# A change to a kernel

A Trainium2 kernel in raw Bass. Each change is traced through the code before it is run; then its result is given, and at the end why.

## The inputs

From the reference program:

~~~python
kernel_name = 'mk_gnn_resnorm_d1_gnn_r32_950bf6'
~~~

The reference program's inputs, by name, type and shape:

~~~text
x: float32 [50000, 128]
src: int32 [50000]
dst: int32 [50000]
edge_attr_3: float32 [50000, 3]
edge_weight: float32 [50000]
L0_gnn_W_up0: float32 [32, 32]
L0_gnn_W_up1: float32 [32, 32]
L0_gnn_mlp_w0: float32 [8, 64]
L0_gnn_mlp_b0: float32 [64]
L0_gnn_mlp_w1: float32 [64, 64]
L0_gnn_mlp_b1: float32 [64]
L0_gnn_mlp_w2: float32 [64, 128]
L0_gnn_mlp_b2: float32 [128]
L0_gnn_W_out0: float32 [64, 32]
L0_gnn_W_out1: float32 [64, 32]
~~~

## The kernel

This version passes the check below. Parts that the changes do not touch are left out, as marked.

~~~python
from contextlib import ExitStack
import concourse.bass as bass
from concourse import mybir
from concourse.alu_op_type import AluOpType as ALU
F32 = mybir.dt.float32
I32 = mybir.dt.int32
ACT = mybir.ActivationFunctionType
AX_X = mybir.AxisListType.X
P = 128
N = 50000
E = 50000
D = 128
MUL = 32
NB = 8
# ... lines 15 to 39 stand in the diff
            return ctx.enter_context(nc.sbuf_tensor(name, shape, dt))
        def psum(name, shape):
            return ctx.enter_context(nc.psum_tensor(name, shape, F32))
        def sem(name):
# ... lines 44 to 66 stand in the diff
        norm = sb("norm", [P, TILES])
        len_all = sb("len_all", [P, TILES])
        len_clip = sb("len_clip", [P, TILES])
        basis_all = sb("basis_all", [P, TILES, NB])
        index_now = sb("index_now", [P, 2, 2, G], I32)
        sender = sb("sender", [P, 2, G, D])
        basis = sb("basis", [P, 2, G * NB])
        dst_now = sb("dst_now", [P, 2, G])
# ... lines 75 to 81 left out
        rowf = sb("rowf", [P, 2, G])
        wts = sb("wts", [P, 2, G, D])
        mid = sb("mid", [P, 2, G, MIDW])
        proj = sb("proj", [P, 2, G, 3 * MUL])
# ... lines 86 to 104 stand in the diff
        ps_wts = psum("ps_wts", [P, G, D])
# ... lines 106 to 117 stand in the diff
        weights = sem("weights")
        zeroed = sem("zeroed")
        index_in = sem("index_in")
        pool_staged = sem("pool_staged")
        pool_passed = sem("pool_passed")
        gathered = [sem(f"gathered{b}") for b in range(2)]
        basis_staged = sem("basis_staged")
# ... lines 125 to 137 left out
        dve_step = sem("dve_step")
        dve_step_dot = sem("dve_step_dot")
        wts_ready = sem("wts_ready")
        mid_ready = sem("mid_ready")
        sum_ps = [sem(f"sum_ps{r}") for r in range(2)]
        sum_ready = [sem(f"sum_ready{r}") for r in range(2)]
# ... lines 144 to 160 stand in the diff
            a = a.unsqueeze(axis)
# ... lines 162 to 226 stand in the diff
                               base=0, pattern=[[-1, P]], channel_multiplier=1).then_inc(consts, 1)
            pool.affine_select(out=earlier[:, :], in_=earlier[:, :], compare_op=ALU.is_gt, fill=0.0,
                               base=0, pattern=[[-1, P]], channel_multiplier=1).then_inc(consts, 1)
            def stage(s, b, gathers=True, scatters=True, reused=True):
                if reused:
                    pool.wait_ge(gathered[b], 8 * G * ((min(s, UNITS) if isinstance(s, int) else s) - b))
                if scatters:
                    pool.wait_ge(rows_ready, s - LAG + 1)
# ... lines 235 to 242 stand in the diff
                if scatters:
                    pool.wait_ge(msg_ready, v + 1)
                pool.sem_inc(pool_passed, 1)
                for i in range(G):
                    if gathers:
                        pool.indirect_dma_start(sender[:, b, i, :], None, x,
# ... lines 249 to 264 stand in the diff
                        stage(s + 1, 1 - b, **following)
            pool.wait_ge(index_in, 1)
            stage(0, 0, scatters=False, reused=False)
# ... lines 268 to 306 stand in the diff
                pe.wait_ge(basis_staged, u + 1)
                if k >= 1:
                    pe.wait_ge(hid1_ready, u)
                pe.transpose(ps_hid[0:G * NB, 2, :], basis[:, b, :], ident[:, :]).then_inc(basisT_ps, 1)
                if k >= 1:
                    pe.wait_ge(same_ready, u)
                for i in range(G):
                    mm = pe.transpose(ps_dst[:, i, :], dst_now[:, b, i:i + 1].broadcast_to([P, P]), ident[:, :])
                mm.then_inc(dst_ps, 1)
# ... lines 316 to 318 left out
                for i in range(G):
                    mm = pe.transpose(ps_sT[:, P * i:P * (i + 1)], sender[:, b, i, :], ident[:, :])
                mm.then_inc(senderT_ps, 1)
            def hidden0(u, k):
                b = k % 2
                pe.wait_ge(basisT_ready, u + 1)
                for q in range(2):
                    mm = pe.matmul(ps_hid[:, q, :], mlp0[:, q, :], basisT[:, b, :], start=True, stop=True)
# ... lines 327 to 368 left out
            def unit(u, k, tail=False):
                if not tail:
                    turn(u, k)
                    hidden0(u, k)
                    project_up(u, k)
                    hidden1(u, k)
                if k >= 1:
                    sums(u - 1, k - 1, 0)
                if not tail:
                    radial(u, k)
                if k >= 1:
                    sums(u - 1, k - 1, 1)
                    project_out(u - 1, k - 1)
            for u in range(2):
                unit(u, u)
            with pe.Fori(1, UNITS // 2) as j:
                for k in range(2):
                    unit(2 * j + k, 4 + k)
            unit(UNITS, UNITS, tail=True)
# ... lines 388 to 402 stand in the diff
                rows = up_raw[MUL + c:MUL + c + 3 * (MUL - 1) + 1:3, MUL * (c + 1):MUL * (c + 2)]
                act.dma_start(rows, W_up1).then_inc(loaded, 16)
            for i in range(G):
                act.dma_start(mlp0[NB * i:NB * (i + 1), i // 2, HID * (i % 2):HID * (i % 2 + 1)], w0
                             ).then_inc(loaded, 16)
            for s in range(2):
                half = slice(HID * s, HID * (s + 1))
                act.dma_start(mlp1[half, half], w1).then_inc(loaded, 16)
                act.dma_start(mlp2[half, s, :], w2).then_inc(loaded, 16)
# ... lines 412 to 422 stand in the diff
            act.activation(basis_all[:, :, :], basis_all[:, :, :], ACT.Square, scale=float(NB - 1)
                           ).then_inc(act_pre, 1)
            act.wait_ge(act_pre, 2)
            act.activation(basis_all[:, :, :], basis_all[:, :, :], ACT.Exp, scale=-0.5).then_inc(act_pre, 1)
# ... lines 427 to 429 left out
            for k in range(4):
                for h in range(2):
                    rows = slice(MUL * k, MUL * (k + 1))
                    y = 3 ** 0.5 if k == 2 or (k == 0 and h == 1) else 1.0
                    mm = act.mul(outw[rows, h, :], out_raw[rows, h, :], by * y)
                mm.then_inc(weights, 1)
# ... lines 436 to 442 stand in the diff
                act.copy(sumT[:, b, 2 * r:2 * r + 2, :, :], ps_sum[r][:, :, :, :]).then_inc(sum_ready[r], 1)
            def msg_out(v, k):
                b = k % 2
                act.wait_ge(msg_ps, v + 1)
                if k >= 2:
                    for i in range(2, G):
                        act.wait_ge(scattered[b][i], 8 * (v - b))
                act.copy(msg[:, b, :, 0:MUL], ps_msg[:, :, 0:MUL])
                act.copy(msg[:, b, :, MUL:D].rearrange("p i (k c) -> p i c k", c=3),
                         ps_msg[:, :, MUL:D].rearrange("p i (c k) -> p i c k", c=3)).then_inc(msg_ready, 1)
            def unit(u, k, tail=False, last=False):
                b = k % 2
                if not tail:
                    act.wait_ge(basisT_ps, u + 1)
                    act.copy(basisT[:, b, :], ps_hid[0:G * NB, 2, :]).then_inc(basisT_ready, 1)
                    act.wait_ge(senderT_ps, u + 1)
                    act.copy(senderT[:, b, :], ps_sT[:, :]).then_inc(senderT_ready, 1)
                    if not last:
                        stage(u + 2, k)
                    act.wait_ge(hid0_ps, u + 1)
                    act.activation(hid0[:, b, :], ps_hid[:, 0:2, :].rearrange("p q e -> p (q e)"), ACT.Silu,
                                   bias=bias0[:, :]).then_inc(hid0_ready, 1)
                if not tail:
                    act.wait_ge(hid1_ps, u + 1)
                    act.activation(hid1[:, b, :], ps_hid[:, 2:4, :].rearrange("p q e -> p (q e)"), ACT.Silu,
                                   bias=bias1[:, :]).then_inc(hid1_ready, 1)
                if k >= 1:
# ... lines 470 to 521 stand in the diff
            dve.reciprocal(norm[:, :], norm[:, :]).then_inc(dve_pre, 1)
            dve.wait_ge(dve_pre, 7)
            dve.tensor_tensor(vec_all[:, :, :], vec_all[:, :, :], wide(norm[:, :], 2, 3), ALU.mult
                              ).then_inc(dve_pre, 1)
            dve.wait_ge(act_pre, 3)
            dve.tensor_tensor(basis_all[:, :, :], basis_all[:, :, :], wide(len_all[:, :], 2, NB), ALU.mult
                              ).then_inc(prepared, 1)
            dve.wait_ge(dve_pre, 8)
# ... lines 530 to 536 stand in the diff
                dve.tensor_tensor(same[:, b, :, :], ps_dst[:, :, :], wide(dst_col, 2, P), ALU.is_equal
                                  ).then_inc(same_ready, 1)
                dve.wait_ge(same_ready, u + 1)
                for i in range(G):
# ... lines 541 to 547 stand in the diff
                dve.wait_ge(dve_step, 5 * u + 3)
                dve.tensor_tensor(index[:, bass.ds(u + LAG, 1), 1, :].rearrange("p s i -> p (s i)"), rowf[:, b, :],
                                  dst_col, ALU.add).then_inc(rows_ready, 1)
            def products(u, k):
# ... lines 552 to 558 left out
                dve.tensor_tensor(w, ps_wts[:, :, :], wide(bias2[:, :], 1, G), ALU.add).then_inc(wts_ready, 1)
# ... lines 560 to 563 left out
                dve.tensor_tensor(md[:, :, 8 * MUL:9 * MUL], w[:, :, MUL:2 * MUL], s, ALU.mult
                                  ).then_inc(dve_step, 1)
                dve.tensor_tensor(pairs[:, :, 1:4, MUL:2 * MUL], v, wide(w[:, :, 2 * MUL:3 * MUL], 2, 3), ALU.mult)
                dve.wait_ge(dve_step, 5 * u + 5)
                dve.tensor_reduce(dot[:, b, :, :], pj.rearrange("p i c k -> p i k c"), AX_X, ALU.add
                                  ).then_inc(dve_step_dot, 1)
                dve.tensor_tensor(pairs[:, :, 1:4, 0:MUL], wide(md[:, :, 8 * MUL:9 * MUL], 2, 3), wide(y, 3, MUL),
                                  ALU.mult)
                dve.wait_ge(dve_step_dot, u + 1)
                dve.tensor_tensor(md[:, :, MUL:2 * MUL], w[:, :, 3 * MUL:D], dot[:, b, :, :], ALU.mult
                                  ).then_inc(mid_ready, 1)
# ... lines 575 to 619 stand in the diff
def kernel(**inputs):
    import numpy as _np
# ... lines 622 to 634 left out
~~~

## The check

Each version is built for the chip and then run in the instruction-level simulator with its race detector on. The run must end, and the outputs must be finite and agree with the reference within bounds. A version can fail by a data race, a semaphore race, a deadlock, NaN or inf, wrong values, a read of memory that it has not written, or a refusal by the build. The simulator fills memory that was never written with NaN and refuses most reads of bytes that still belong to an earlier tile.

## Change 1, to the kernel above

~~~diff
--- before.py
+++ after.py
@@ -15,25 +15,29 @@
 HID = 64
 AVG = 16.0
 EPS = 1e-5
-PITCH = -(-E // P)
-LAST = E - (P - 1) * PITCH
 G = 4
-UNITS = -(-PITCH // G)
-UNITS += UNITS % 2
+ROWE = G * P
+UNITS = -(-E // ROWE)
+FULL = E // ROWE
 TILES = UNITS * G
+PAIRS = UNITS // 2
 LAG = 4
-LONE = 10
+DELAY = 5
+SPARE = 3 * P
 MIDW = 9 * MUL
 ROWS = 13
 CHUNK = P * ROWS
 CHUNKS = N // CHUNK
 REST = N - CHUNKS * CHUNK
-ZCOLS = 2500
-PIECES = N * D // (P * ZCOLS)
-assert LONE % 2 == 0 and LAG % 2 == 0 and UNITS > LONE + LAG
-assert N * D % (P * ZCOLS) == 0 and PIECES % 2 == 0 and CHUNKS % 2 == 0 and REST <= P
+PIECE = 2500
+PIECES = N // PIECE
+ROUNDS = 3
+SSTEPS = 7 + 3 * ROUNDS
+RSQRT_BITS = float(0x5f3759df)
+assert UNITS % 2 == 0 and LAG % 2 == 0 and UNITS <= P and FULL == UNITS - 1 and FULL >= 96
+assert CHUNKS % 2 == 0 and N % PIECE == 0 and REST <= P
 def bass_gnn(nc, x, src, dst, edge_vec, edge_len, W_up0, W_up1, w0, b0, w1, b1, w2, b2, W_out0, W_out1, out):
-    acc = [nc.dram_tensor(f"acc{m}", (N + P, D), F32, kind="Internal").ap() for m in range(2)]
+    acc = nc.dram_tensor("acc", (N + SPARE, D), F32, kind="Internal").ap()
     ctx = ExitStack()
     with ctx:
         def sb(name, shape, dt=F32):
@@ -44,23 +48,47 @@
             return ctx.enter_context(nc.semaphore(name))
         ident = sb("ident", [P, P])
         earlier = sb("earlier", [P, P])
-        dump_row = sb("dump_row", [P, TILES], I32)
-        dump_rowf = sb("dump_rowf", [P, G])
-        zeros = sb("zeros", [P, ZCOLS])
+        dump_row = sb("dump_row", [P, 2], I32)
+        dump_rowf = sb("dump_rowf", [P, 2])
+        zeros = sb("zeros", [P, SPARE // P, D])
         centers = sb("centers", [P, NB])
         up_raw = sb("up_raw", [P, D])
         up = sb("up", [P, D])
         mlp0 = sb("mlp0", [G * NB, 2, 2 * HID])
         mlp1 = sb("mlp1", [2 * HID, 2 * HID])
         mlp2 = sb("mlp2", [2 * HID, 2, D])
+        start = sb("start", [HID, 2])
         bias0 = sb("bias0", [2 * HID, 1])
         bias1 = sb("bias1", [2 * HID, 1])
         bias2 = sb("bias2", [P, D])
         out_raw = sb("out_raw", [P, 2, 2 * MUL])
         outw = sb("outw", [P, 2, 2 * MUL])
-        src_all = sb("src_all", [P, TILES], I32)
-        dst_int = sb("dst_int", [P, TILES], I32)
-        dst_all = sb("dst_all", [P, TILES])
+        src_raw = sb("src_raw", [UNITS, G, P], I32)
+        dst_raw = sb("dst_raw", [UNITS, G, P], I32)
+        src_rawf = sb("src_rawf", [UNITS, G, P])
+        dst_rawf = sb("dst_rawf", [UNITS, G, P])
+        len_raw = sb("len_raw", [UNITS, G, P])
+        vec_raw = sb("vec_raw", [UNITS, G, P, 3])
+        low_raw = sb("low_raw", [UNITS, G])
+        high_raw = sb("high_raw", [UNITS, G])
+        low = sb("low", [1, UNITS, G])
+        high = sb("high", [1, UNITS, G])
+        meet = sb("meet", [1, TILES])
+        meet_too = sb("meet_too", [1, TILES])
+        piece_int = sb("piece_int", [1, UNITS], I32)
+        pieces = sb("pieces", [1, UNITS])
+        meet_unit = sb("meet_unit", [1, UNITS])
+        by_index = sb("by_index", [1, UNITS])
+        orders = sb("orders", [1, UNITS])
+        scatter_orders = sb("scatter_orders", [1, UNITS], I32)
+        least = [sb(f"least{k}", [1, 2 * P]) for k in range(2)]
+        final_int = sb("final_int", [1, UNITS], I32)
+        rising = sb("rising", [1, UNITS])
+        final = sb("final", [1, 1 + UNITS])
+        fresh = sb("fresh", [1, UNITS])
+        dense_orders = sb("dense_orders", [1, DELAY + UNITS], I32)
+        done_count = sb("done_count", [1, 2], I32)
+        dst_all = sb("dst_all", [P, UNITS, G])
         index = sb("index", [P, UNITS + LAG, 2, G], I32)
         vec_all = sb("vec_all", [P, TILES, 3])
         vec_sq = sb("vec_sq", [P, TILES, 3])
@@ -86,19 +114,16 @@
         dot = sb("dot", [P, 2, G, MUL])
         sumT = sb("sumT", [P, 2, G, 2, P])
         msg = sb("msg", [P, 2, G, D])
-        part0 = sb("part0", [P, 2, ROWS, D])
-        part1 = sb("part1", [P, 2, ROWS, D])
         total = sb("total", [P, 2, ROWS, D])
         normed = sb("normed", [P, 2, ROWS, D])
-        stats = sb("stats", [P, 2, ROWS, 6])
-        mean = sb("mean", [P, 2, ROWS])
-        half_gap = sb("half_gap", [P, 2, ROWS])
-        gap_sq = sb("gap_sq", [P, 2, ROWS])
-        var = sb("var", [P, 2, ROWS])
-        std = sb("std", [P, 2, ROWS])
-        rstd = sb("rstd", [P, 2, ROWS])
-        shift = sb("shift", [P, 2, ROWS])
-        eps = sb("eps", [P, 1])
+        stats = sb("stats", [P, ROWS, 6])
+        mean = sb("mean", [P, ROWS])
+        half_gap = sb("half_gap", [P, ROWS])
+        gap_sq = sb("gap_sq", [P, ROWS])
+        var = sb("var", [P, ROWS])
+        bits = sb("bits", [P, ROWS], I32)
+        rstd = sb("rstd", [P, ROWS])
+        shift = sb("shift", [P, ROWS])
         ps_hid = psum("ps_hid", [P, 4, P])
         ps_sT = psum("ps_sT", [P, G * P])
         ps_up = psum("ps_up", [P, G, D])
@@ -106,12 +131,21 @@
         ps_dst = psum("ps_dst", [P, G, P])
         ps_sum = [psum(f"ps_sum{r}", [P, 2, 2, P]) for r in range(2)]
         ps_msg = psum("ps_msg", [P, G, D])
+        ps_src, ps_len, ps_low, ps_high = ps_sT[:, :].rearrange("p (i e) -> p i e", i=G), ps_wts, ps_msg, ps_hid
+        ps_vec = [ps_up] + [a[:, :, :, :].rearrange("p i h e -> p (i h) e") for a in ps_sum]
         cleared = sem("cleared")
         consts = sem("consts")
         loaded = sem("loaded")
         edges_in = sem("edges_in")
-        acc_init = [[sem(f"acc_init{m}_{k}") for k in range(2)] for m in range(2)]
+        edges_f32 = sem("edges_f32")
+        tile_ends = sem("tile_ends")
+        planes = sem("planes")
+        ends_ps = sem("ends_ps")
+        act_planes = sem("act_planes")
+        acc_init = sem("acc_init")
         spare_rows = sem("spare_rows")
+        table_step = sem("table_step")
+        tables = sem("tables")
         dve_pre = sem("dve_pre")
         act_pre = sem("act_pre")
         prepared = sem("prepared")
@@ -144,17 +178,14 @@
         msg_ps = sem("msg_ps")
         msg_ready = sem("msg_ready")
         scattered = [[sem(f"scattered{b}_{i}") for i in range(G)] for b in range(2)]
-        parts_in = [sem(f"parts_in{b}") for b in range(2)]
-        total_ready = sem("total_ready")
+        total_in = [sem(f"total_in{b}") for b in range(2)]
         stat_step = sem("stat_step")
-        var_ready = sem("var_ready")
-        std_ready = sem("std_ready")
         shift_ready = sem("shift_ready")
         normed_ready = sem("normed_ready")
         stored = [sem(f"stored{b}") for b in range(2)]
         block = ctx.enter_context(nc.Block())
         WEIGHT_DMAS = 1 + 3 + G + 2 + 2 + 4 + 1 + 4
-        SPANS = [(0, 112), (112, 15)]
+        SPANS = [(0, 96), (96, FULL - 96)]
         def column(v):
             return v.rearrange("(k a) -> k a", a=1)
         def wide(a, axis, n):
@@ -162,65 +193,73 @@
             shape = list(a.shape)
             shape[axis] = n
             return a.broadcast_to(shape)
+        def turns(a, w):
+            return a.rearrange("p (j w) (q r) -> p w q j r", w=2, r=2)[:, w]
+        def row_tiles(a, w):
+            return a[:, 2 * w:2 * w + 2, 0:UNITS].rearrange("p q (j r) -> p q j r", r=2)
         @block.sync
         def _(sp):
             sp.wait_ge(zeroed, 1)
-            for m in range(2):
-                sp.dma_start(acc[m][N:N + P, :], zeros[:, 0:D]).then_inc(spare_rows, 16)
-            for m in (1, 0):
-                whole = acc[m][0:N, :].rearrange("n d -> (n d)")
-                for k in range(PIECES):
-                    piece = slice(k * P * ZCOLS, (k + 1) * P * ZCOLS)
-                    source = zeros[:, :] if m == 1 else x.rearrange("n d -> (n d)")[piece].rearrange(
-                        "(p f) -> p f", p=P)
-                    if k >= 2:
-                        sp.wait_ge(acc_init[m][k % 2], 16 * (k // 2))
-                    sp.dma_start(whole[piece].rearrange("(p f) -> p f", p=P), source
-                                 ).then_inc(acc_init[m][k % 2], 16)
-            for i in range(2, G):
+            sp.dma_start(acc[N:N + SPARE, :].rearrange("(p k) d -> p k d", p=P), zeros[:, :, :]).then_inc(spare_rows, 16)
+            for k in range(PIECES):
+                if k >= 1:
+                    sp.wait_ge(acc_init, 16 * k)
+                rows = slice(k * PIECE, (k + 1) * PIECE)
+                to, of = (a[rows, :].rearrange("n d -> (n d)").rearrange("(p f) -> p f", p=P) for a in (acc, x))
+                sp.dma_start(to, of).then_inc(acc_init, 16)
+            sp.wait_ge(acc_init, 16 * PIECES)
+            sp.wait_ge(tables, 1)
+            def load(h, b):
+                c = 2 * h + b
+                sp.wait_ge(normed_ready, c + 1)
+                sp.dma_start(total[:, b, :, :].rearrange("p r d -> p (r d)"),
+                             acc[bass.ds(c * CHUNK, CHUNK), :].rearrange("(p r) d -> p (r d)", p=P)
+                             ).then_inc(total_in[b], 16)
+            def landed(v, b):
+                for i in range(2, G):
+                    sp.wait_ge(scattered[b][i], 8 * (v - b) + 16)
+            with sp.Fori(0, PAIRS) as j:
                 for b in range(2):
-                    sp.wait_ge(scattered[b][i], 8 * UNITS)
-            def load(c, b, first):
-                if not first:
-                    sp.wait_ge(total_ready, c - 1)
-                for part, a in ((part0, acc[0]), (part1, acc[1])):
-                    sp.dma_start(part[:, b, :, :].rearrange("p r d -> p (r d)"),
-                                 a[bass.ds(c * CHUNK, CHUNK), :].rearrange("(p r) d -> p (r d)", p=P)
-                                 ).then_inc(parts_in[b], 16)
-            def store(c, b):
-                sp.wait_ge(normed_ready, c + 1)
-                sp.dma_start(out[bass.ds(c * CHUNK, CHUNK), :].rearrange("(p r) d -> p (r d)", p=P),
-                             normed[:, b, :, :].rearrange("p r d -> p (r d)")).then_inc(stored[b], 16)
-            load(0, 0, True)
-            load(1, 1, True)
-            with sp.Fori(0, CHUNKS // 2 - 1) as i:
+                    v = 2 * j + b
+                    order = sp.value_load(dense_orders[0:1, bass.ds(v + DELAY, 1)], min_val=0,
+                                          max_val=2 * CHUNKS - 2)
+                    for half in range(2):
+                        with sp.If((order // 2 if half else order) % 2):
+                            landed(v, b)
+                            load(order // 4, half)
+            for b in range(2):
+                landed(UNITS - 2 + b, b)
+            done = sp.value_load(done_count[0:1, 0:1], min_val=0, max_val=CHUNKS - 1)
+            with sp.If(done % 2):
+                load(done // 2, 1)
+            with sp.Fori((done + 1) // 2, CHUNKS // 2) as h:
                 for b in range(2):
-                    load(2 * i + 2 + b, b, False)
-                    store(2 * i + b, b)
-            sp.wait_ge(total_ready, CHUNKS - 1)
-            for part, a in ((part0, acc[0]), (part1, acc[1])):
-                sp.dma_start(part[0:REST, 0, 0, :], a[CHUNKS * CHUNK:N, :]).then_inc(parts_in[0], 16)
+                    load(h, b)
+            sp.wait_ge(normed_ready, CHUNKS + 1)
+            sp.dma_start(total[0:REST, 0, 0, :], acc[CHUNKS * CHUNK:N, :]).then_inc(total_in[0], 16)
             for b in range(2):
-                store(CHUNKS - 2 + b, b)
-            sp.wait_ge(normed_ready, CHUNKS + 1)
-            sp.dma_start(out[CHUNKS * CHUNK:N, :], normed[0:REST, 0, 0, :]).then_inc(stored[0], 16)
-            sp.wait_ge(stored[0], 16 * (CHUNKS // 2 + 1))
-            sp.wait_ge(stored[1], 16 * (CHUNKS // 2))
+                sp.wait_ge(stored[b], 16 * (CHUNKS // 2 + 2 - b))
         @block.gpsimd
         def _(pool):
-            pool.memset(src_all[:, :], 0).then_inc(cleared, 1)
-            pool.iota(dump_row[:, :], [[0, TILES]], base=N, channel_multiplier=1).then_inc(cleared, 1)
-            pool.memset(len_all[:, :], 0.0).then_inc(cleared, 1)
-            pool.memset(vec_all[:, :, :], 0.0).then_inc(cleared, 1)
+            pool.memset(src_raw[96:UNITS, :, :], 0).then_inc(cleared, 1)
+            pool.iota(dst_raw[96:UNITS, :, :], [[0, G], [1, P]], base=N + 2 * P, channel_multiplier=0).then_inc(cleared, 1)
+            pool.memset(len_raw[96:UNITS, :, :], 0.0).then_inc(cleared, 1)
+            pool.memset(vec_raw[96:UNITS, :, :, :], 0.0).then_inc(cleared, 1)
             pool.wait_ge(cleared, 4)
-            pool.tensor_copy(dst_int[:, :], dump_row[:, :]).then_inc(cleared, 1)
+            pool.iota(dump_row[:, :], [[P, 2]], base=N, channel_multiplier=1).then_inc(cleared, 1)
             for a in (up_raw[:, :], mlp0[:, :, :], mlp1[:, :], mlp2[:, :, :]):
                 pool.memset(a, 0.0)
             pool.memset(out_raw[:, :, :], 0.0).then_inc(consts, 1)
             for k in range(NB):
                 pool.memset(centers[:, k:k + 1], k / (NB - 1))
             pool.memset(ident[:, :], 0.0)
-            pool.memset(eps[:, :], EPS)
+            pool.iota(by_index[:, :], [[1, UNITS]], base=0, channel_multiplier=0,
+                      allow_small_or_imprecise_dtypes=True)
+            pool.memset(final[:, :], 0.0)
+            pool.memset(dense_orders[:, :], 0)
+            pool.memset(meet[:, :], 0.0)
+            for a in least:
+                pool.memset(a[:, :], float(N))
             pool.memset(earlier[:, :], 1.0).then_inc(consts, 1)
             pool.wait_ge(consts, 2)
             pool.affine_select(out=ident[:, :], in_=ident[:, :], compare_op=ALU.not_equal, fill=1.0,
@@ -235,8 +274,12 @@
                 first, last = (0 if gathers else 1), (2 if scatters else 1)
                 pool.tensor_copy(index_now[:, b, first:last, :], index[:, bass.ds(s, 1), first:last, :]
                                  .rearrange("p s a i -> p (s a) i")).then_inc(pool_staged, 1)
-            def step(s, b, gathers=True, scatters=True, reused=True, lone=False, begins=False, following=None):
+            def step(s, b, gathers=True, scatters=True, reused=True, loop=True, following=None):
                 v, c = s - LAG, (b + LAG) % 2
+                if scatters:
+                    order = pool.value_load(scatter_orders[0:1, bass.ds(v, 1)], min_val=0, max_val=4 * PIECES)
+                    pool.wait_ge(acc_init, 16 * (order // 4) + 16)
+                    meets = [order % 2] + (G - 1) * [(order // 2) % 2]
                 pool.wait_ge(pool_staged, s + 1)
                 if gathers and reused:
                     pool.wait_ge(senderT_ps, s - 1)
@@ -249,16 +292,20 @@
                                                 bass.IndirectOffsetOnAxis(ap=index_now[:, b, 0, i:i + 1], axis=0)
                                                 ).then_inc(gathered[b], 16)
                     if scatters:
-                        back = 1 if lone else 2
-                        if i >= back:
-                            pool.wait_ge(scattered[c][i - back], 8 * (v - c) + 16)
-                            pool.sem_inc(pool_passed, 1)
-                        elif not begins:
-                            pool.wait_ge(scattered[1 - c][G + i - back], 8 * (v - c) + 16 * c)
-                            pool.sem_inc(pool_passed, 1)
-                        m = 1 if lone else i % 2
-                        pool.indirect_dma_start(acc[m], bass.IndirectOffsetOnAxis(ap=index_now[:, b, 1, i:i + 1],
-                                                                                  axis=0),
+                        if i >= 1:
+                            before = scattered[c][i - 1], 8 * (v - c) + 16
+                        else:
+                            before = scattered[1 - c][G - 1], 8 * (v - c) + 16 * c
+                        if i >= 2:
+                            pool.wait_ge(scattered[c][i - 2], 8 * (v - c) + 16)
+                        elif loop:
+                            pool.wait_ge(scattered[1 - c][G - 2 + i], 8 * (v - c) + 16 * c)
+                        if loop:
+                            pool.wait_ge(before[0], before[1] - 16 + 16 * meets[i])
+                        elif i >= 1 or s > LAG:
+                            pool.wait_ge(*before)
+                        pool.sem_inc(pool_passed, 1)
+                        pool.indirect_dma_start(acc, bass.IndirectOffsetOnAxis(ap=index_now[:, b, 1, i:i + 1], axis=0),
                                                 msg[:, c, i, :], None, compute_op=ALU.add
                                                 ).then_inc(scattered[c][i], 16)
                     if i == 1 and following is not None:
@@ -268,39 +315,37 @@
             for s in range(LAG):
                 step(s, s % 2, scatters=False, reused=s >= 2,
                      following=dict(scatters=s + 1 >= LAG, reused=s + 1 >= 2))
-            for k in range(2):
-                pool.wait_ge(acc_init[1][k], 16 * PIECES // 2)
-            pool.wait_ge(spare_rows, 32)
-            step(LAG, 0, lone=True, begins=True, following={})
-            step(LAG + 1, 1, lone=True, following={})
-            with pool.Fori(LAG // 2 + 1, (LONE + LAG) // 2) as j:
-                for b in range(2):
-                    step(2 * j + b, b, lone=True, following={})
-            for k in range(2):
-                pool.wait_ge(acc_init[0][k], 16 * PIECES // 2)
-            with pool.Fori((LONE + LAG) // 2, UNITS // 2 - 1) as j:
+            pool.wait_ge(spare_rows, 16)
+            pool.wait_ge(tables, 1)
+            for s in range(LAG, LAG + 4):
+                step(s, s % 2, loop=False, following={})
+            with pool.Fori((LAG + 4) // 2, PAIRS - 1) as j:
                 for b in range(2):
                     step(2 * j + b, b, following={})
             for s in range(UNITS - 2, UNITS + LAG):
-                step(s, s % 2, gathers=s < UNITS,
+                step(s, s % 2, gathers=s < UNITS, loop=False,
                      following=dict(gathers=s + 1 < UNITS) if s + 1 < UNITS + LAG else None)
-            def add(c, k, rows=ROWS, parts=P):
-                b = k % 2
-                pool.wait_ge(parts_in[b], c * 16 + 32 - 16 * b)
-                if k >= 2:
-                    pool.wait_ge(normed_ready, c - 1)
-                pool.tensor_tensor(total[0:parts, b, 0:rows, :], part0[0:parts, b, 0:rows, :],
-                                   part1[0:parts, b, 0:rows, :], ALU.add).then_inc(total_ready, 1)
-            for c in range(2):
-                add(c, c)
-            with pool.Fori(1, CHUNKS // 2) as j:
-                for k in range(2):
-                    add(2 * j + k, 2 + k)
-            add(CHUNKS, CHUNKS, 1, REST)
         @block.tensor
         def _(pe):
             pe.wait_ge(consts, 4)
+            pe.wait_ge(edges_f32, 1)
+            pe.wait_ge(edges_in, 16 * 12)
+            for a, to in ((src_rawf, ps_src), (dst_rawf, ps_dst), (len_raw, ps_len)):
+                for q in range(G):
+                    mm = pe.transpose(to[:, q, 0:UNITS], a[:, q, :], ident[0:UNITS, 0:UNITS])
+                mm.then_inc(planes, 1)
+            for c, to in enumerate(ps_vec):
+                for q in range(G):
+                    mm = pe.transpose(to[:, q, 0:UNITS], vec_raw[:, q, :, c], ident[0:UNITS, 0:UNITS])
+                mm.then_inc(planes, 1)
+            pe.wait_ge(tile_ends, 2)
+            for a, to in ((low_raw, ps_low), (high_raw, ps_high)):
+                for q in range(G):
+                    mm = pe.transpose(to[0:1, q, 0:UNITS], a[:, q:q + 1], ident[0:UNITS, 0:UNITS])
+                mm.then_inc(ends_ps, 1)
             pe.wait_ge(weights, 5)
+            pe.wait_ge(act_planes, 4)
+            pe.wait_ge(prepared, 5)
             pe.wait_ge(loaded, 16 * WEIGHT_DMAS)
             def turn(u, k):
                 b = k % 2
@@ -388,15 +433,14 @@
         @block.scalar
         def _(act):
             act.wait_ge(cleared, 5)
-            for a, v, w in ((src_all, src, 1), (dst_int, dst, 1), (len_all, edge_len, 1), (vec_all, edge_vec, 3)):
+            for a, v, w in ((src_raw, src, 1), (dst_raw, dst, 1), (len_raw, edge_len, 1), (vec_raw, edge_vec, 3)):
                 flat = v if w == 1 else v.rearrange("e c -> (e c)")
-                to = a if w == 1 else a[:, :, :].rearrange("p t c -> p (t c)")
-                for p0, n in SPANS:
-                    act.dma_start(to[p0:p0 + n, 0:PITCH * w],
-                                 flat[p0 * PITCH * w:(p0 + n) * PITCH * w].rearrange("(p t) -> p t", p=n)
-                                 ).then_inc(edges_in, 16)
-                act.dma_start(to[P - 1:P, 0:LAST * w],
-                             flat[(P - 1) * PITCH * w:E * w].rearrange("(p t) -> p t", p=1)).then_inc(edges_in, 16)
+                to = a[:, :, :].rearrange("r q p -> r (q p)") if w == 1 else a[:, :, :, :].rearrange("r q p c -> r (q p c)")
+                for r0, n in SPANS:
+                    act.dma_start(to[r0:r0 + n, :], flat[r0 * ROWE * w:(r0 + n) * ROWE * w].rearrange("(r e) -> r e", r=n)
+                                  ).then_inc(edges_in, 16)
+                act.dma_start(to[FULL:UNITS, 0:(E - FULL * ROWE) * w],
+                              flat[FULL * ROWE * w:E * w].rearrange("(r e) -> r e", r=1)).then_inc(edges_in, 16)
             act.wait_ge(consts, 1)
             act.dma_start(up_raw[0:MUL, 0:MUL], W_up0).then_inc(loaded, 16)
             for c in range(3):
@@ -412,11 +456,20 @@
                 act.dma_start(bias0[half, :], column(b0)).then_inc(loaded, 16)
                 act.dma_start(bias1[half, :], column(b1)).then_inc(loaded, 16)
             act.dma_start(bias2[:, :], b2.partition_broadcast(P)).then_inc(loaded, 16)
+            for b in range(2):
+                act.dma_start(start[:, b:b + 1], column(b0)).then_inc(stored[b], 16)
             for h in range(2):
                 for k in range(2):
                     w = W_out0 if h == 0 and k == 0 else W_out1
                     act.dma_start(out_raw[2 * MUL * k:2 * MUL * (k + 1), h, MUL * k:MUL * (k + 1)], w
                                  ).then_inc(loaded, 16)
+            len_units = len_all[:, :].rearrange("p (v i) -> p v i", i=G)
+            vec_units = vec_all[:, :, :].rearrange("p (v i) c -> p v i c", i=G)
+            for k, (a, to) in enumerate([(ps_len, len_units)] + [(ps_vec[c], vec_units[:, :, :, c]) for c in range(3)]):
+                act.wait_ge(planes, 3 + k)
+                for w in range(2):
+                    mm = act.copy(turns(to, w), row_tiles(a, w))
+                mm.then_inc(act_planes, 1)
             act.wait_ge(dve_pre, 1)
             act.activation(norm[:, :], norm[:, :], ACT.Sqrt).then_inc(act_pre, 1)
             act.wait_ge(dve_pre, 4)
@@ -436,7 +489,8 @@
             def stage(u, k):
                 b = k % 2
                 act.copy(basis[:, b, :].rearrange("p (i k) -> p i k", k=NB), basis_all[:, bass.ds(u * G, G), :])
-                act.copy(dst_now[:, b, :], dst_all[:, bass.ds(u * G, G)]).then_inc(basis_staged, 1)
+                act.copy(dst_now[:, b, :], dst_all[:, bass.ds(u, 1), :].rearrange("p v i -> p (v i)")
+                         ).then_inc(basis_staged, 1)
             def sums_out(v, k, r):
                 b = k % 2
                 act.wait_ge(sum_ps[r], v + 1)
@@ -470,52 +524,78 @@
                     sums_out(u - 1, k - 1, 0)
                     sums_out(u - 1, k - 1, 1)
                     msg_out(u - 1, k - 1)
-            act.wait_ge(prepared, 3)
+            act.wait_ge(prepared, 5)
+            act.sem_inc(normed_ready, 2)
+            def normalise(h, b, rows=ROWS, parts=P):
+                c = 2 * h + b
+                act.wait_ge(shift_ready, c + 1)
+                act.wait_ge(stored[b], 16 * h + 16)
+                for r in range(rows):
+                    mm = act.activation(normed[0:parts, b, r, :], total[0:parts, b, r, :], ACT.Identity,
+                                        scale=rstd[0:parts, r:r + 1], bias=shift[0:parts, r:r + 1])
+                mm.then_inc(normed_ready, 1)
+                act.wait_ge(normed_ready, c + 3)
+                if parts == P:
+                    to = out[bass.ds(c * CHUNK, CHUNK), :].rearrange("(p r) d -> p (r d)", p=P)
+                    act.dma_start(to, normed[:, b, :, :].rearrange("p r d -> p (r d)")).then_inc(stored[b], 16)
+                else:
+                    act.dma_start(out[CHUNKS * CHUNK:N, :], normed[0:parts, b, 0, :]).then_inc(stored[b], 16)
+            def dense(u):
+                order = act.value_load(dense_orders[0:1, bass.ds(u, 1)], min_val=0, max_val=2 * CHUNKS - 2)
+                for half in range(2):
+                    with act.If((order // 2 if half else order) % 2):
+                        normalise(order // 4, half)
             stage(0, 0)
             stage(1, 1)
             for u in range(2):
                 unit(u, u)
-            with act.Fori(1, UNITS // 2 - 1) as j:
+            act.wait_ge(tables, 1)
+            with act.Fori(1, PAIRS - 1) as j:
                 for k in range(2):
                     unit(2 * j + k, 4 + k)
+                    dense(2 * j + k)
             for u in range(UNITS - 2, UNITS):
                 unit(u, u, last=True)
+                dense(u)
             unit(UNITS, UNITS, tail=True)
-            def normalise(c, k, rows=ROWS, parts=P):
-                b = k % 2
-                act.wait_ge(var_ready, c + 1)
-                act.activation(std[0:parts, b, 0:rows], var[0:parts, b, 0:rows], ACT.Sqrt, bias=eps[0:parts, :]
-                               ).then_inc(std_ready, 1)
-                act.wait_ge(shift_ready, c + 1)
-                if k >= 2:
-                    act.wait_ge(stored[b], c * 8 - 8 * b)
-                for r in range(rows):
-                    mm = act.activation(normed[0:parts, b, r, :], total[0:parts, b, r, :], ACT.Identity,
-                                        scale=rstd[0:parts, b, r:r + 1], bias=shift[0:parts, b, r:r + 1])
-                mm.then_inc(normed_ready, 1)
-            for c in range(2):
-                normalise(c, c)
-            with act.Fori(1, CHUNKS // 2) as j:
-                for k in range(2):
-                    normalise(2 * j + k, 2 + k)
-            normalise(CHUNKS, CHUNKS, 1, REST)
+            done = act.value_load(done_count[0:1, 1:2], min_val=0, max_val=CHUNKS - 1)
+            with act.If(done % 2):
+                normalise(done // 2, 1)
+            with act.Fori((done + 1) // 2, CHUNKS // 2) as h:
+                for b in range(2):
+                    normalise(h, b)
+            normalise(CHUNKS // 2, 0, 1, REST)
         @block.vector
         def _(dve):
-            dve.memset(zeros[:, :], 0.0).then_inc(zeroed, 1)
+            dve.memset(zeros[:, :, :], 0.0).then_inc(zeroed, 1)
             dve.wait_ge(edges_in, 16 * 12)
-            dve.tensor_copy(index[:, 0:UNITS, 0, :], src_all[:, :].rearrange("p (s i) -> p s i", i=G)
-                            ).then_inc(index_in, 1)
-            dve.wait_ge(consts, 4)
+            dve.tensor_copy(src_rawf[:, :, :], src_raw[:, :, :])
+            dve.tensor_copy(dst_rawf[:, :, :], dst_raw[:, :, :]).then_inc(edges_f32, 1)
+            dve.wait_ge(edges_f32, 1)
+            dve.tensor_reduce(low_raw[:, :], dst_rawf[:, :, :], AX_X, ALU.min).then_inc(tile_ends, 1)
+            dve.tensor_reduce(high_raw[:, :], dst_rawf[:, :, :], AX_X, ALU.max).then_inc(tile_ends, 1)
+            dve.wait_ge(planes, 1)
+            for w in range(2):
+                mm = dve.tensor_copy(turns(index[:, 0:UNITS, 0, :], w), row_tiles(ps_src, w))
+            mm.then_inc(index_in, 1)
+            dve.wait_ge(planes, 2)
+            for w in range(2):
+                dve.tensor_copy(turns(dst_all[:, :, :], w), row_tiles(ps_dst, w)).then_inc(prepared, 1)
+            dve.wait_ge(ends_ps, 2)
+            for w in range(2):
+                dve.tensor_copy(turns(low[:, :, :], w), row_tiles(ps_low[0:1, :, :], w))
+                mm = dve.tensor_copy(turns(high[:, :, :], w), row_tiles(ps_high[0:1, :, :], w))
+            mm.then_inc(prepared, 1)
+            dve.wait_ge(act_planes, 4)
             dve.tensor_tensor(vec_sq[:, :, :], vec_all[:, :, :], vec_all[:, :, :], ALU.mult).then_inc(prepared, 1)
-            dve.wait_ge(prepared, 1)
+            dve.wait_ge(prepared, 4)
             dve.tensor_reduce(norm[:, :], vec_sq[:, :, :], AX_X, ALU.add).then_inc(dve_pre, 1)
-            dve.tensor_copy(dump_rowf[:, :], dump_row[:, 0:G]).then_inc(dve_pre, 1)
+            dve.tensor_copy(dump_rowf[:, :], dump_row[:, :]).then_inc(dve_pre, 1)
             dve.tensor_scalar(len_clip[:, :], len_all[:, :], 0.0, 1.0, ALU.max, ALU.min).then_inc(dve_pre, 1)
             dve.wait_ge(dve_pre, 3)
             dve.tensor_tensor(basis_all[:, :, :], wide(len_clip[:, :], 2, NB), wide(centers[:, :], 1, TILES),
                               ALU.subtract).then_inc(dve_pre, 1)
             dve.tensor_scalar(len_all[:, :], len_all[:, :], 1.0, NB ** 0.5, ALU.is_le, ALU.mult).then_inc(dve_pre, 1)
-            dve.tensor_copy(dst_all[:, :], dst_int[:, :]).then_inc(prepared, 1)
             dve.wait_ge(act_pre, 1)
             dve.tensor_scalar(norm[:, :], norm[:, :], 1e-12, None, ALU.add).then_inc(dve_pre, 1)
             dve.wait_ge(dve_pre, 6)
@@ -530,7 +610,7 @@
             dve.wait_ge(loaded, 16 * WEIGHT_DMAS)
             def equal_receivers(u, k):
                 b = k % 2
-                dst_col = dst_all[:, bass.ds(u * G, G)]
+                dst_col = dst_all[:, bass.ds(u, 1), :].rearrange("p v i -> p (v i)")
                 dve.wait_ge(dst_ps, u + 1)
                 if k >= 2:
                     dve.wait_ge(sum_ps[1], u - 1)
@@ -541,7 +621,8 @@
                     mm = dve.tensor_tensor_reduce(junk[:, b, i, :], same[:, b, i, :], earlier[:, :], 1.0, 0.0,
                                                   ALU.mult, ALU.add, count[:, b, i:i + 1])
                 mm.then_inc(dve_step, 1)
-                dve.tensor_tensor(rowf[:, b, :], dump_rowf[:, :], dst_col, ALU.subtract).then_inc(dve_step, 1)
+                dve.tensor_tensor(rowf[:, b, :].rearrange("p (h r) -> p h r", r=2), wide(dump_rowf[:, :], 1, G // 2),
+                                  dst_col.rearrange("p (h r) -> p h r", r=2), ALU.subtract).then_inc(dve_step, 1)
                 dve.wait_ge(dve_step, 5 * u + 2)
                 dve.scalar_tensor_tensor(out=rowf[:, b, :], in0=count[:, b, :], scalar=1.0, in1=rowf[:, b, :],
                                          op0=ALU.min, op1=ALU.mult).then_inc(dve_step, 1)
@@ -575,45 +656,116 @@
             def unit(u, k):
                 equal_receivers(u, k)
                 products(u, k)
-            for u in range(2):
-                unit(u, u)
-            with dve.Fori(1, UNITS // 2) as j:
-                for k in range(2):
-                    unit(2 * j + k, 4 + k)
-            def statistics(c, k, rows=ROWS, parts=P):
-                b = k % 2
-                dve.wait_ge(total_ready, c + 1)
+            def make_orders():
+                steps = [0]
+                def link(ins):
+                    steps[0] += 1
+                    ins.then_inc(table_step, 1)
+                    dve.wait_ge(table_step, steps[0])
+                lo, hi = (a[:, :, :].rearrange("p v i -> p (v i)") for a in (low, high))
+                by_unit = meet[:, :].rearrange("p (v i) -> p v i", i=G)
+                link(dve.tensor_tensor(meet[:, 1:TILES], hi[:, 0:TILES - 1], lo[:, 1:TILES], ALU.is_ge))
+                link(dve.tensor_tensor(meet_too[:, 1:TILES], hi[:, 1:TILES], lo[:, 0:TILES - 1], ALU.is_ge))
+                link(dve.tensor_tensor(meet[:, 1:TILES], meet[:, 1:TILES], meet_too[:, 1:TILES], ALU.mult))
+                link(dve.tensor_reduce(meet_unit[:, :], by_unit[:, :, 1:G], AX_X, ALU.max))
+                link(dve.tensor_reduce(pieces[:, :], high[:, :, :], AX_X, ALU.max))
+                link(dve.tensor_scalar(piece_int[:, :], pieces[:, :], -(PIECE - 1) / 2, 1.0 / PIECE, ALU.add, ALU.mult))
+                link(dve.tensor_copy(pieces[:, :], piece_int[:, :]))
+                link(dve.tensor_scalar(pieces[:, :], pieces[:, :], float(PIECES - 1), 4.0, ALU.min, ALU.mult))
+                link(dve.scalar_tensor_tensor(out=orders[:, :], in0=meet_unit[:, :], scalar=2.0, in1=pieces[:, :],
+                                              op0=ALU.mult, op1=ALU.add))
+                link(dve.tensor_tensor(scatter_orders[:, :], orders[:, :], by_unit[:, :, 0], ALU.add))
+                link(dve.tensor_reduce(least[0][:, 0:UNITS], low[:, :, :], AX_X, ALU.min))
+                link(dve.tensor_copy(least[1][:, 0:UNITS], least[0][:, 1:UNITS + 1]))
+                now, reach = 1, 1
+                link(dve.tensor_scalar(least[0][:, 0:UNITS], least[1][:, 0:UNITS], float(N), None, ALU.min))
+                now = 0
+                while reach < UNITS:
+                    link(dve.tensor_tensor(least[1 - now][:, 0:UNITS], least[now][:, 0:UNITS],
+                                           least[now][:, reach:UNITS + reach], ALU.min))
+                    now, reach = 1 - now, 2 * reach
+                link(dve.tensor_scalar(final_int[:, :], least[now][:, 0:UNITS], -(CHUNK - 1) / 2, 1.0 / CHUNK,
+                                       ALU.add, ALU.mult))
+                link(dve.tensor_copy(rising[:, :], final_int[:, :]))
+                link(dve.tensor_scalar(rising[:, :], rising[:, :], float(CHUNKS - 1), None, ALU.min))
+                link(dve.tensor_tensor(least[0][:, P:P + UNITS], rising[:, :], by_index[:, :], ALU.subtract))
+                now, reach = 0, 1
+                while reach < UNITS:
+                    link(dve.tensor_tensor(least[1 - now][:, P:P + UNITS], least[now][:, P:P + UNITS],
+                                           least[now][:, P - reach:P + UNITS - reach], ALU.min))
+                    now, reach = 1 - now, 2 * reach
+                link(dve.scalar_tensor_tensor(out=final[:, 1:1 + UNITS], in0=least[now][:, P:P + UNITS], scalar=1.0,
+                                              in1=by_index[:, :], op0=ALU.min, op1=ALU.add))
+                dve.tensor_copy(done_count[:, 0:1], final[:, UNITS:UNITS + 1])
+                link(dve.tensor_copy(done_count[:, 1:2], final[:, UNITS - DELAY:UNITS - DELAY + 1]))
+                link(dve.tensor_scalar(rising[:, :], final[:, 1:1 + UNITS], -1.0, 0.0, ALU.add, ALU.max))
+                link(dve.tensor_scalar(final_int[:, :], rising[:, :], -0.5, 0.5, ALU.add, ALU.mult))
+                link(dve.tensor_copy(orders[:, :], final_int[:, :]))
+                link(dve.scalar_tensor_tensor(out=rising[:, :], in0=orders[:, :], scalar=-2.0, in1=rising[:, :],
+                                              op0=ALU.mult, op1=ALU.add))
+                link(dve.scalar_tensor_tensor(out=fresh[:, :], in0=rising[:, :], scalar=1.0, in1=fresh[:, :],
+                                              op0=ALU.add, op1=ALU.mult))
+                dve.scalar_tensor_tensor(out=dense_orders[:, DELAY:DELAY + UNITS], in0=orders[:, :],
+                                         scalar=4.0, in1=fresh[:, :], op0=ALU.mult, op1=ALU.add).then_inc(tables, 1)
+                dve.wait_ge(tables, 1)
+            def statistics(h, b, rows=ROWS, parts=P):
+                c = 2 * h + b
+                dve.wait_ge(total_in[b], 16 * h + 16)
                 for r in range(rows):
-                    mm = dve.bn_stats(stats[0:parts, b, r, :], total[0:parts, b, r, :])
+                    mm = dve.bn_stats(stats[0:parts, r, :], total[0:parts, b, r, :])
                 mm.then_inc(stat_step, 1)
-                st = stats[0:parts, b, 0:rows, :]
-                mn, hg, gs = (a[0:parts, b, 0:rows] for a in (mean, half_gap, gap_sq))
-                vr, sd, rs, sh = (a[0:parts, b, 0:rows] for a in (var, std, rstd, shift))
-                dve.wait_ge(stat_step, 5 * c + 1)
+                st = stats[0:parts, 0:rows, :]
+                mn, hg, gs = (a[0:parts, 0:rows] for a in (mean, half_gap, gap_sq))
+                vr, rs, sh = (a[0:parts, 0:rows] for a in (var, rstd, shift))
+                step = SSTEPS * c + 1
+                dve.wait_ge(stat_step, step)
                 dve.tensor_tensor(mn, st[:, :, 1], st[:, :, 4], ALU.add)
                 dve.tensor_tensor(vr, st[:, :, 2], st[:, :, 5], ALU.add)
                 dve.tensor_tensor(hg, st[:, :, 1], st[:, :, 4], ALU.subtract).then_inc(stat_step, 1)
-                dve.wait_ge(stat_step, 5 * c + 2)
-                dve.tensor_scalar(mn, mn, 0.5, None, ALU.mult)
+                dve.wait_ge(stat_step, step + 1)
                 dve.scalar_tensor_tensor(out=gs, in0=hg, scalar=0.25, in1=hg, op0=ALU.mult, op1=ALU.mult
                                          ).then_inc(stat_step, 1)
-                dve.wait_ge(stat_step, 5 * c + 3)
-                dve.scalar_tensor_tensor(out=vr, in0=vr, scalar=1.0 / D, in1=gs, op0=ALU.mult, op1=ALU.add
-                                         ).then_inc(var_ready, 1)
-                dve.wait_ge(std_ready, c + 1)
-                if k >= 2:
-                    dve.wait_ge(normed_ready, c - 1)
-                dve.reciprocal(rs, sd).then_inc(stat_step, 1)
-                dve.wait_ge(stat_step, 5 * c + 4)
-                dve.scalar_tensor_tensor(out=sh, in0=mn, scalar=-1.0, in1=rs, op0=ALU.mult, op1=ALU.mult
+                dve.tensor_scalar(vr, vr, 1.0 / D, EPS, ALU.mult, ALU.add).then_inc(stat_step, 1)
+                dve.wait_ge(stat_step, step + 3)
+                dve.tensor_tensor(vr, vr, gs, ALU.add).then_inc(stat_step, 1)
+                dve.wait_ge(stat_step, step + 4)
+                dve.tensor_scalar(bits[0:parts, 0:rows], vr.bitcast(I32), 1, None, ALU.logical_shift_right
+                                  ).then_inc(stat_step, 1)
+                dve.wait_ge(stat_step, step + 5)
+                dve.wait_ge(normed_ready, c + 2)
+                dve.tensor_scalar(rs.bitcast(I32), bits[0:parts, 0:rows], -1.0, RSQRT_BITS, ALU.mult, ALU.add
+                                  ).then_inc(stat_step, 1)
+                for k in range(ROUNDS):
+                    dve.wait_ge(stat_step, step + 6 + 3 * k)
+                    dve.tensor_tensor(gs, rs, rs, ALU.mult).then_inc(stat_step, 1)
+                    dve.wait_ge(stat_step, step + 7 + 3 * k)
+                    dve.scalar_tensor_tensor(out=gs, in0=gs, scalar=-0.5, in1=vr, op0=ALU.mult, op1=ALU.mult
+                                             ).then_inc(stat_step, 1)
+                    dve.wait_ge(stat_step, step + 8 + 3 * k)
+                    dve.scalar_tensor_tensor(out=rs, in0=gs, scalar=1.5, in1=rs, op0=ALU.add, op1=ALU.mult
+                                             ).then_inc(stat_step, 1)
+                dve.wait_ge(stat_step, step + 6 + 3 * ROUNDS)
+                dve.scalar_tensor_tensor(out=sh, in0=mn, scalar=-0.5, in1=rs, op0=ALU.mult, op1=ALU.mult
                                          ).then_inc(shift_ready, 1)
-                dve.nop().then_inc(stat_step, 1)
-            for c in range(2):
-                statistics(c, c)
-            with dve.Fori(1, CHUNKS // 2) as j:
+            def dense(u):
+                order = dve.value_load(dense_orders[0:1, bass.ds(u, 1)], min_val=0, max_val=2 * CHUNKS - 2)
+                for half in range(2):
+                    with dve.If((order // 2 if half else order) % 2):
+                        statistics(order // 4, half)
+            for u in range(2):
+                unit(u, u)
+            make_orders()
+            with dve.Fori(1, PAIRS) as j:
                 for k in range(2):
-                    statistics(2 * j + k, 2 + k)
-            statistics(CHUNKS, CHUNKS, 1, REST)
+                    unit(2 * j + k, 4 + k)
+                    dense(2 * j + k)
+            done = dve.value_load(done_count[0:1, 1:2], min_val=0, max_val=CHUNKS - 1)
+            with dve.If(done % 2):
+                statistics(done // 2, 1)
+            with dve.Fori((done + 1) // 2, CHUNKS // 2) as h:
+                for b in range(2):
+                    statistics(h, b)
+            statistics(CHUNKS // 2, 0, 1, REST)
 _INS = ['x', 'src', 'dst', 'edge_attr_3', 'edge_weight', 'L0_gnn_W_up0', 'L0_gnn_W_up1', 'L0_gnn_mlp_w0',
         'L0_gnn_mlp_b0', 'L0_gnn_mlp_w1', 'L0_gnn_mlp_b1', 'L0_gnn_mlp_w2', 'L0_gnn_mlp_b2', 'L0_gnn_W_out0',
         'L0_gnn_W_out1']
~~~

### Trace

1. The diff, in order.
 - Constants: UNITS = ceil(50000/512) = 98, FULL = 97, TILES = 392, PAIRS = 49. CHUNKS = 30 with CHUNK 1664, REST = 80, PIECES = 20, SSTEPS = 16.
 - DRAM: two accumulators become one `acc` with 384 spare rows.
 - SBUF: `part0`, `part1`, `std` and `eps` go. Raw edge planes, row-0 tables (`low`, `high`, `meet`, `least`, `final`, `fresh`, `dense_orders`, ...) and `start` arrive.
 - PSUM: `ps_src`, `ps_len`, `ps_low`, `ps_high` and `ps_vec` are aliases of existing banks.
 - Semaphores: `edges_f32`, `tile_ends`, `planes`, `ends_ps`, `act_planes`, `acc_init`, `table_step`, `tables` and `total_in` are new.
 - sync: initialises `acc`, then loads chunks as `dense_orders` directs.
 - gpsimd: new memsets and iotas, conditional scatter waits, no `add`.
 - tensor: prologue transposes of the raw planes.
 - scalar: row-major edge loads, plane copies, `normalise` interleaved by `dense(u)`, output stores.
 - vector: plane copies, `make_orders`, a bit-trick rsqrt in `statistics`, and `dense(u)`.

2. Constants and space. 98 is even, 98 <= 128, 97 = 98 - 1 and 97 >= 96. 30 is even, 50000 = 20 * 2500, and 80 <= 128. All asserts hold. `part0` and `part1` free 2 * 2 * 13 * 512 = 26624 bytes per partition, and `zeros` drops from 10000 to 1536. The raw planes add 5 * 2048 + 6144 = 16384 bytes, and each row-0 table is at most 1568 bytes. Large growth does not appear.

3. Raw planes. The loads wait on `cleared` 5. Four memset/iota increments plus `dump_row` give 5. They are 12 DMAs, matching `edges_in, 16 * 12`. Rows 0..95, row 96 (FULL - 96 = 1) and row 97 with 50000 - 49664 = 336 edges cover everything. The padding of row 97 comes from memsets and, for `dst_raw`, an iota, all of which start at partition 96 and which the `cleared` wait orders before the DMA.

4. Prologue PE. `ident` is complete at `consts` 4. Could a transpose read an unwritten plane? `edges_f32` 1 covers `src_rawf` and `dst_rawf`, and `edges_in` covers the others. `planes` rises to 6: src 1, dst 2, len 3, vec 4, 5, 6. Scalar waits `3 + k` for k = 0..3, so 3 to 6. `ends_ps` rises to 2 after `tile_ends` 2. Before reusing these banks PE waits for `act_planes` 4 and `prepared` 5.

5. Count of `prepared`: two for `dst_all`, one for low/high, one for `vec_sq`, one for `basis_all`, so 5. The wait of 4 before the norm reduction includes `vec_sq`. `index_in` 1 precedes the `prepared` increments in DVE order, and PE's `prepared` 5 follows every read of `ps_src`.

6. `statistics` counts. Increments per chunk: bn 1, half gap 2, gs 3, vr 4, vr + gs 5, bits 6, rs 7, nine for three rounds, 16. The last wait is step + 15 = 16c + 16. That equals SSTEPS * (c + 1), so nothing stalls. `normed_ready` starts at 2 from scalar's `sem_inc`, so chunk 0's waits of 1 (sync) and 2 (DVE) pass.

7. `stored`. `start` gives 16 to each. Slot 0 then gets 15 chunks and the remainder, 16 * 17, and sync waits for 16 * (15 + 2 - 0). Slot 1 gets 16 * 16 against 16 * (15 + 2 - 1). Both balance.

8. Pool scatter orders. `scatter_orders` is orders + by_unit[..., 0], at most 4 * 19 + 2 + 1 = 79, inside max_val 80. The highest acc_init wait is 16 * 19 + 16 = 320 = 16 * PIECES. `meet[0, 0]` is not computed by DVE but is memset by pool before `consts` 2, and DVE's prologue depends on that through PE, whose transposes follow `consts` 4.

9. Tables in `make_orders`, name by name. Does each source have an earlier writer?
 - `low`, `high`: copied from PSUM under `prepared`.
 - `meet_too[:, 1:TILES]`: written, then read over the same range.
 - `least`: memset to N by pool, both buffers whole, so the shifts past UNITS and the window P - reach read N.
 - `pieces`, `piece_int`, `meet_unit`, `orders`, `final_int`, `rising`: each is an `out` before it is an input.
 - `by_index`: pool's iota.
 - `final`: memset, then columns 1 to 98 written. `done_count` reads columns 98 and 93.
 - `fresh`: the first instruction naming it is `dve.scalar_tensor_tensor(out=fresh[:, :], in0=rising[:, :], scalar=1.0, in1=fresh[:, :], op0=ALU.add, op1=ALU.mult)`. It is an input there as well as the output.

10. Who writes `fresh` before that read? Pool's memset group lists `final`, `dense_orders`, `meet`, `least` and `earlier`; `fresh` is absent. The name is new in this diff, so an unchanged left-out line cannot hold its writer, and every added line is printed. No DMA targets it. The arithmetic wants a 0/1 flag, whether `final` rose at this unit: the last order is 4 * orders + (parity + 1) * fresh, whose low bits `dense` tests. Column 0 of `final`, cleared by pool, has no reader at all, consistent with the difference `final[u+1] - final[u]` being computed nowhere.

11. Consequence on the machine. `rising` holds 0 or 1, so in0 + 1 is 1 or 2. Multiplied by NaN-filled `fresh`, all 98 entries are NaN. The next instruction forms orders * 4 + NaN and stores it as int32 in `dense_orders[:, 5:103]`, then `tables` rises. Sync's `value_load` of entry 0 + DELAY reads such an entry, with bounds 0 to 58. No data value and no schedule avoids the read: `make_orders()` runs once, unconditionally, right after units 0 and 1. The read is also ahead of every chunk load and store.

12. Is anything met earlier? Pool's and scalar's `tables` waits are released only after `make_orders`. Before it come units 0 and 1, whose DVE work needs gathers and PE/ACT work only; scalar runs both units before its own `tables` wait. For PE, unit 2 may proceed meanwhile. DVE reaches the tables without needing a scatter, so no cycle precedes the fault. The two-scalar `tensor_scalar` forms and the int32 outputs are ordinary DVE operands in SBUF; the integer add in the rsqrt trick is rounded in fp32, which three Newton rounds repair. That part comes later anyway.

13. Weighing. The certain fault is the read of `fresh`, an SBUF tensor nobody wrote. NaN would be its carrier, and a converted order outside its bounds or a skipped chunk would be later symptoms. The root and first event is a read of never-written memory. The semaphore counts worked out above balance and offer no earlier rival. The forecast is failure by the unwritten read, with a NaN report the nearest alternative wording.

Verdict before the run: it reads memory that it has not written, or goes out of bounds (chance of passing: 3 in 100).

### Result

The version read memory that it had not written, or went out of bounds.

~~~text
RuntimeError: Attempt to read data for sbuf tensor fresh (id: 46) accessed memory that's uninitialized
~~~

## Trying a fix

Steps 9 and 10 found this fault: the message's sbuf tensor `fresh` is `in1` of the instruction that first writes it. A repair must supply `final[u+1] - final[u]` over UNITS columns; directly after `final` is linked, both operands are complete.

~~~diff
--- before.py
+++ after.py
@@ -697,4 +697,5 @@
                 link(dve.scalar_tensor_tensor(out=final[:, 1:1 + UNITS], in0=least[now][:, P:P + UNITS], scalar=1.0,
                                               in1=by_index[:, :], op0=ALU.min, op1=ALU.add))
+                link(dve.tensor_tensor(fresh[:, :], final[:, 1:1 + UNITS], final[:, 0:UNITS], ALU.subtract))
                 dve.tensor_copy(done_count[:, 0:1], final[:, UNITS:UNITS + 1])
                 link(dve.tensor_copy(done_count[:, 1:2], final[:, UNITS - DELAY:UNITS - DELAY + 1]))
~~~

The subtraction writes all 98 columns and `link` waits for it before the multiply. `final` rises by 0 or 1 per unit, so the largest order is 4 * 14 + 1 = 57, inside 58. `link` counts its own steps, and no tile is added. The main risk is a fault in the interleaved loads and normalisation that the early stop hid; the printed counts balance, so passing is likely. Chance of passing: 86 in 100.

The patched version stopped with an error in the simulator.

~~~text
ValueError: acc: access pattern [[1664, 128], [1, 1664]] at element offset 6389760, with 4-byte elements, reaches past the end of the 25796608-byte array that holds it
~~~

### A second try, on top of the first

The first fault is gone: the orders now drive loads, and a fault that it hid shows. Offset 6389760 / 128 is row 49920 = 30 * CHUNK, so sync's `load` has c = 30, that is h = 15, b = 0. An order cannot give it: `rising` stops at 29, so `order // 4` is at most 14. `load(done // 2, 1)` gives only odd c. What is left is `sp.Fori((done + 1) // 2, CHUNKS // 2)` with `done` 29: its range 15 to 15 is empty, yet the message shows its body entered, so the loop evidently does not skip an empty range. The clamp `float(CHUNKS - 1)` in `make_orders` admits 29. One repair is to leave every tail loop one turn. Lowering that clamp to 28 serves sync, scalar and vector alike, with agreeing counts.

~~~diff
--- before.py
+++ after.py
@@ -688,5 +688,5 @@
                                        ALU.add, ALU.mult))
                 link(dve.tensor_copy(rising[:, :], final_int[:, :]))
-                link(dve.tensor_scalar(rising[:, :], rising[:, :], float(CHUNKS - 1), None, ALU.min))
+                link(dve.tensor_scalar(rising[:, :], rising[:, :], float(CHUNKS - 2), None, ALU.min))
                 link(dve.tensor_tensor(least[0][:, P:P + UNITS], rising[:, :], by_index[:, :], ALU.subtract))
                 now, reach = 0, 1
~~~

With `done` at most 28 the tail loops start at 14 or lower and run at least once; chunk 28 moves from the interleaved part to the tail on all three engines, so `total_in`, `normed_ready` and `stored` keep their totals. The clamp stays monotone, so `fresh` stays 0 or 1. The run got as far as sync's tail without another complaint. What remains is the remainder, the end waits and the comparison of values. Chance of passing: 82 in 100.

The patched version passed the check.

The run confirms both repairs as a cure under the check; the patched version was not run on a chip. Chunk 28 loses its early load in sync. The try said it "moves from the interleaved part to the tail on all three engines"; scalar and vector read a count taken DELAY units earlier, so there it may already have been in the tail. The three `max_val=CHUNKS - 1` bounds on `done` still admit 29 and could be lowered.

## Why change 1 failed

Two rules decide the case. The check refuses most reads of memory that was never written, this vector instruction's read of `fresh` among them, which caught the flag's missing subtraction. And a counted loop with a start found at run time must be given a range that is not empty, or stand under a condition that skips it when the range is empty: the second run shows that this loop does not pass one over.

Before the change neither could arise in these lines. No `fresh` existed, and the chunk loops ran over fixed ranges such as `Fori(1, CHUNKS // 2)`, which always hold a turn. The change made the start depend on the data and left the limit on `rising` one too high.

A chip would be harmed by the first fault (not run). The code leaves `dense_orders` resting on leftover bytes. With leftovers of zero, for instance, no chunk is ordered, yet the last loops begin at `(done + 1) // 2`. Once `done` is large enough, `total_in` waits such as `16 * h + 16` then ask for loads that were never issued.

The trace in hindsight. The forecast was right. Steps 9 and 10 decided it.

Step 9 has a false part: "the window P - reach read N". For `reach` 1 to 16 the columns below P do hold N, but the window at 32 starts at column 96 and at 64 starts at column 64. Columns up to 97 were overwritten by the first minimum pass, which writes `0:UNITS`, so they hold suffix minima. They are written bytes, so the message is unaffected.

Step 1 calls `acc_init` new. The diff shows that a nested list of four semaphores under that name became one semaphore, which does not affect the forecast.

Step 11's NaN orders and bad `value_load` were not run: the simulator stopped at the read. Step 12 rests partly on left-out lines of `products` and `turn`, though the result confirms that DVE reached the tables.

The trace balanced the tail's counts but did not try the largest `done` in `Fori((done + 1) // 2, CHUNKS // 2)`. That second fault came later in the run, so the forecast did not depend on it.

To carry over. When a change adds a chain of small table computations, take each new tensor and find the first instruction that names it; if that instruction takes it as an input, an earlier writer must be found. A cleared element that nothing reads can point to a missing instruction. Where a loop's start comes from such a table, try the largest value and see that the range still holds a turn.
